# A change to a kernel

A Trainium2 kernel in raw Bass. Each change is traced through the code before it is run; then its result is given, and at the end why.

## The inputs

From the reference program:

~~~python
kernel_name = 'mk_flamingo_gated_d1_seqx_r8_f60df6'
~~~

The reference program's inputs, by name, type and shape:

~~~text
x: float32 [16, 100, 128]
ctx_1024: float32 [16, 1444, 128]
mask_BxS2_fk0: float32 [16, 1444]
g_xattn: float32 [1]
g_ffn: float32 [1]
L0_xattn_w_input: float32 [1, 128]
L0_xattn_dot_scale: float32 [128]
L0_ffn_W_router: float32 [8, 128]
L0_ffn_W_gate: float32 [8, 512, 128]
L0_ffn_W_up: float32 [8, 512, 128]
L0_ffn_W_down: float32 [8, 128, 512]
~~~

## The kernel

This version passes the check below. Parts that the changes do not touch are left out, as marked.

~~~python
from contextlib import ExitStack
import concourse.bass as bass
from concourse import mybir
ALU = mybir.AluOpType
ACT = mybir.ActivationFunctionType
F32 = mybir.dt.float32
F32R = mybir.dt.float32r
I32 = mybir.dt.int32
U32 = mybir.dt.uint32
X = mybir.AxisListType.X
P = 128
CHUNKS = 12
GROUPS = 3
GROUP = CHUNKS // GROUPS
RING = 4
LAG = 3
NEG = -1e30
LOWEST = -3.0e38
EPS = 1e-5
EULER = 2.718281828459045
def key_order(keys):
    full, extra = divmod(keys, CHUNKS)
# ... lines 23 to 29 stand in the diff
    B, Q, D = x.shape
    K = ctx.shape[1]
    E = w_router.shape[1]
    W = w_experts.shape[1]
    F = W // 3 // E
    FC = F // P
    UP, DOWN = E * F, 2 * E * F
    WC, DC = DOWN // B, E * F // B
    rows, starts = key_order(K)
    full = K // CHUNKS
# ... lines 40 to 58 stand in the diff
        def sem(name):
            return stack.enter_context(nc.semaphore(name))
        psum = stack.enter_context(nc.psum_tensor("psum", [P, 8, 512], F32))
        scores_ps = psum[:, 0:3, :].rearrange("p a n -> p (a n)")
        ring_ps = [psum[:, 3 + g, :] for g in range(GROUPS)]
        router_ps = psum[:, 6, :]
# ... lines 65 to 71 left out
        x_all = sb("x_all", [Q, B, D])
# ... lines 73 to 76 left out
        tanh_g = sb("tanh_g", [P, 2])
        wr_sb = sb("wr_sb", [P, E])
        w_raw = sb("w_raw", [P, 2, WC])
        w_hi = sb("w_hi", [P, DOWN], F32R)
        w_lo = sb("w_lo", [P, DOWN], F32R)
        w_down = sb("w_down", [P, E * F])
        ctx_sb = sb("ctx_sb", [P, RING, CHUNKS, D])
        ctxT = sb("ctxT", [P, K])
        scores = sb("scores", [P, K])
# ... lines 86 to 97 stand in the diff
        recip = sb("recip", [Q, 1])
        gain = sb("gain", [Q, 1])
        stats2 = sb("stats2", [Q, 2, 6])
        mv2 = sb("mv2", [Q, 2, 2])
        var2 = sb("var2", [Q, 2])
        rstd2 = sb("rstd2", [Q, 2])
        xn2 = sb("xn2", [Q, 2, D])
        xn2T = sb("xn2T", [P, Q])
# ... lines 106 to 112 stand in the diff
        tile_f = sb("tile_f", [Q, LATE, E])
        step_i = sb("step_i", [Q, LATE], I32)
        step_f = sb("step_f", [Q, LATE])
        region_i = sb("region_i", [Q, E + 1], I32)
        region = sb("region", [Q, E + 1])
# ... lines 118 to 120 left out
        before = sb("before", [Q, Q])
        ones = sb("ones", [Q, Q])
        eq = sb("eq", [Q, N, E])
# ... lines 124 to 130 stand in the diff
        idx = sb("idx", [Q, N])
        gap = sb("gap", [Q, N])
        ratio = sb("ratio", [Q, N])
        euler = sb("euler", [Q, N])
        den = sb("den", [Q, N])
        gate1 = sb("gate1", [Q, N])
# ... lines 137 to 139 left out
        earlier = sb("earlier", [Q, E, E])
# ... lines 141 to 145 left out
        rank_sb = sb("rank_sb", [Q, N + 1, E])
        slot = sb("slot", [Q, N, E])
        slot_f = sb("slot_f", [Q, N])
        slot_i = sb("slot_i", [Q, 2, B], U32)
# ... lines 150 to 152 left out
        tile_expert = sb("tile_expert", [Q, T], I32)
        tile_row = sb("tile_row", [Q, T], I32)
# ... lines 155 to 164 stand in the diff
        X_GROUPS = [(0, 1), (1, 4), (4, 8), (8, 12), (12, 16)]
# ... lines 166 to 174 left out
        down_loaded = sem("down_loaded")
# ... lines 176 to 179 left out
        empty_done = sem("empty_done")
        empty_stored = sem("empty_stored")
# ... lines 182 to 184 left out
        mv1_done = sem("mv1_done")
        var1_done = sem("var1_done")
        rstd1_done = sem("rstd1_done")
# ... lines 188 to 199 left out
        attn_raw = sem("attn_raw")
# ... lines 201 to 207 stand in the diff
        rstd2_done = sem("rstd2_done")
# ... lines 209 to 213 left out
        logits_done = sem("logits_done")
        route_step = sem("route_step")
        gap_done = sem("gap_done")
        ratio_done = sem("ratio_done")
        passed_done = sem("passed_done")
        rank_raw = sem("rank_raw")
        rank_done = sem("rank_done")
        placed = sem("placed")
# ... lines 222 to 227 stand in the diff
        rowT_hi_done = sem("rowT_hi_done")
# ... lines 229 to 232 left out
        dest_done = sem("dest_done")
        hidT_raw = sem("hidT_raw")
# ... lines 235 to 241 stand in the diff
                eng.wait_ge(semaphore, value)
        def apart(eng):
            eng.nop(nofuse=True)
        def over_tiles(eng, step, after=None):
# ... lines 246 to 249 left out
            with eng.Fori(0, (LOOP_END - LOOP) // RING) as i:
                for k in range(LOOP, LOOP + RING):
# ... lines 252 to 257 stand in the diff
            def load_x(g):
                b0, b1 = X_GROUPS[g]
                sp.dma_start(x_all[:, b0:b1, :], x[b0:b1, :, :].rearrange("b q d -> q b d")).then_inc(x_loaded[g], 16)
            def load_ctx(b):
# ... lines 262 to 264 left out
                sp.dma_start(ctx_sb[full:full + 1, s, 0:extra, :],
                             ctx[b, full * CHUNKS:K, :].rearrange("(p c) d -> p c d", p=1)).then_inc(ctx_loaded[s], 16)
            def load_mask(b):
                sp.dma_start(maskb[:, b % 2, :], mask_scaled[b, :].partition_broadcast(Q)).then_inc(mask_loaded[b % 2], 16)
# ... lines 269 to 281 stand in the diff
            sp.wait_ge(mask_scaled_done, 1)
            sp.dma_start(mask_scaled, mask_rows).then_inc(mask_stored, 16)
            load_x(1)
            load_ctx(1)
            sp.wait_ge(mask_stored, 16)
# ... lines 287 to 290 left out
            load_x(2)
# ... lines 292 to 298 stand in the diff
            for b in range(B - 2):
                sp.wait_ge(scores_done, b + 1)
                load_mask(b + 2)
                load_weights(b + 2)
# ... lines 303 to 316 stand in the diff
            def clear_tail(e):
# ... lines 318 to 327 stand in the diff
                    sp.wait_ge(late_ready, 1)
                if 2 * RING - 1 <= n < EARLY - 1:
                    for e in range(3 * (n - 2 * RING + 1), min(3 * (n - 2 * RING + 2), E)):
                        clear_tail(e)
            with sp.Fori(0, (LOOP_END - LOOP) // RING) as i:
                for k in range(LOOP, LOOP + RING):
# ... lines 334 to 344 stand in the diff
            def link(ins):
# ... lines 346 to 362 stand in the diff
                nc.gpsimd.memset(lower[:, :, :], 1.0)
                nc.gpsimd.memset(chosen[:, :, :, :], 0.0)
                nc.gpsimd.memset(passed[:, 0:1, :], 0.0)
                nc.gpsimd.memset(origin[:, E:E + 1], float(DUMMY))
                link(nc.gpsimd.memset(ones[:, :], 1.0))
                nc.gpsimd.affine_select(out=before[:, :], in_=before[:, :], compare_op=ALU.is_gt, fill=0.0,
                                        base=0, pattern=[[1, Q]], channel_multiplier=-1)
                nc.gpsimd.affine_select(out=lower[:, :, :], in_=lower[:, :, :], compare_op=ALU.is_gt, fill=0.0,
                                        base=0, pattern=[[1, E], [-1, E]], channel_multiplier=0)
                nc.gpsimd.iota(expert_i[:, :, :], pattern=[[0, N], [1, E]], base=-E, channel_multiplier=0)
# ... lines 373 to 380 stand in the diff
                nc.gpsimd.tensor_copy(tile_f[:, :, :], tile_i[:, :, :]).then_inc(tables_done, 1)
            def copy_pairs(b):
                pool.wait_ge(xn2_done, b + 1)
                apart(pool)
                nc.gpsimd.tensor_copy(pair_rows[:, b, :, 0:D],
                                      xn2[:, b % 2, :].unsqueeze(1).to_broadcast([Q, 2, D])).then_inc(pairs_done, 1)
            def split_weights(b):
                pool.wait_ge(w_hi_done, b + 1)
                apart(pool)
# ... lines 390 to 461 stand in the diff
            act.dma_start(ds_col[:, :], dot_scale.rearrange("(d o) -> d o", o=1)).then_inc(scale_loaded, 16)
# ... lines 463 to 514 left out
            def tile_step(i, k):
# ... lines 516 to 518 left out
                if k < T:
                    act.wait_ge(gate_up_raw, n + 1)
                    wait(act, hidden_done, n - 1)
                    nc.scalar.activation(silu[k % 2], gate_ps[k % 2], ACT.Silu).then_inc(silu_done, 1)
                if 0 <= k - 1 < T:
                    act.wait_ge(hidT_raw, n)
                    wait(act, y_raw, n - 2)
                    nc.scalar.activation(hidT[:, (k - 1) % 2, :], hidT_ps, ACT.Copy).then_inc(hidT_done, 1)
# ... lines 527 to 539 stand in the diff
            nc.vector.tensor_scalar(mask_rows, mask_rows, NEG, None, ALU.mult).then_inc(mask_scaled_done, 1)
            def statistics1(b):
                s = b % 2
                for g, (b0, b1) in enumerate(X_GROUPS):
                    if b == b0:
                        dve.wait_ge(x_loaded[g], 16)
# ... lines 546 to 556 stand in the diff
                n = group_start[g + 1] - group_start[g]
                nc.vector.tensor_scalar(ctxT[:, group_start[g]:group_start[g + 1]], ring_ps[g][:, 0:n],
                                        ds_col[:, 0:1], wi_col[:, 0:1], ALU.mult, ALU.add).then_inc(ctxT_dve, 1)
            def attention_gain(b):
                dve.wait_ge(probs_done, b + 1)
                nc.vector.reciprocal(recip[:, :], rowsum[:, b % RING:b % RING + 1]).then_inc(recip_done, 1)
                dve.wait_ge(recip_done, b + 1)
                nc.vector.tensor_scalar(gain[:, :], recip[:, :], tanh_g[0:Q, 0:1], None, ALU.mult).then_inc(gain_done, 1)
            def residual(b):
                dve.wait_ge(gain_done, b + 1)
                dve.wait_ge(attn_raw, b + 1)
# ... lines 568 to 583 left out
            def masked_max(b):
# ... lines 585 to 587 left out
                wait(dve, probs_done, b)
# ... lines 589 to 593 left out
                nc.vector.tensor_scalar(negmax[:, s], rowmax[:, s], -1.0, None, ALU.mult).then_inc(negmax_done, 1)
            def copy_logits(b):
                dve.wait_ge(logits_raw, b + 1)
                nc.vector.tensor_copy(logits[:, b, :], router_ps[0:Q, P:P + E]).then_inc(logits_done, 1)
            linked = [0]
            def link(ins):
# ... lines 600 to 662 stand in the diff
                if late:
                    link(nc.vector.tensor_tensor(ntiles[:, :], ntiles[:, :], early_tiles[:, :], ALU.subtract))
                link(nc.vector.tensor_tensor(earlier[:, :, :], lower[:, :, :],
                                             ntiles[:, :].unsqueeze(1).to_broadcast([Q, E, E]), ALU.mult))
                link(nc.vector.tensor_reduce(tile_start[:, :], earlier[:, :, :], axis=X, op=ALU.add))
# ... lines 668 to 686 left out
                if late:
                    link(nc.vector.tensor_tensor(tail_row[:, :], count, region[:, 0:E], ALU.add))
                nc.vector.tensor_scalar(tile_row[:, t0:t0 + nt], tile_at[:, 0:nt], float(DUMMY), None,
                                        ALU.min).then_inc(late_ready if late else early_ready, 1)
            def step(b):
# ... lines 692 to 701 stand in the diff
                    attention_gain(b - 1)
                if 0 <= b - 2 < B:
# ... lines 704 to 724 stand in the diff
            normalise1(0)
# ... lines 726 to 732 stand in the diff
            def rowT_low(i, k):
                n = i * RING + k
                dve.wait_ge(rowT_hi_done, n + 1)
                nc.vector.tensor_tensor(rowT_lo[:, k % 2, :], rowT_ps, rowT_hi[:, k % 2, :].bitcast(F32),
                                        ALU.subtract).then_inc(rowT_lo_done, 1)
            def tile_step(i, k):
                n = i * RING + k
                if k + 1 < T:
# ... lines 741 to 748 stand in the diff
                                                   in1=up_ps[k % 2], op0=ALU.mult, op1=ALU.mult).then_inc(hidden_done, 1)
# ... lines 750 to 768 stand in the diff
            def transpose_q(b):
                pe.wait_ge(xn_done, b + 1)
                nc.tensor.transpose(ring_ps[0][:, GROUP * Q:GROUP * Q + Q], xn[:, b % 2, :],
                                    identity[0:Q, 0:Q]).then_inc(qT_raw, 1)
            def transpose_ctx(b):
                s = b % RING
                pe.wait_ge(ctx_loaded[s], 32 * (b // RING + 1))
                for g in range(GROUPS):
# ... lines 777 to 784 left out
                    for c in range(g * GROUP, (g + 1) * GROUP):
                        at = starts[c] - group_start[g]
# ... lines 787 to 808 left out
            def attend(b):
                wait(pe, x2_done, b)
                for g in range(GROUPS):
                    pe.wait_ge(probsT_done, b * GROUPS + g + 1)
                    for c in range(g * GROUP, (g + 1) * GROUP):
                        last = nc.tensor.matmul(attn_ps[0:Q, 0:D], probsT[0:rows[c], c, :], ctx_sb[0:rows[c], b % RING, c, :],
                                                start=(c == 0), stop=(c == CHUNKS - 1))
                last.then_inc(attn_raw, 1)
            def transpose_xn2(b):
                wait(pe, logits_done, b)
                pe.wait_ge(xn2_done, b + 1)
                nc.tensor.transpose(router_ps[:, 0:Q], xn2[:, b % 2, :], identity[0:Q, 0:Q]).then_inc(xn2T_raw, 1)
            def route(b):
                if b == 0:
                    pe.wait_ge(small_loaded, 48)
# ... lines 824 to 855 stand in the diff
                if 0 <= b - 2 < B:
# ... lines 857 to 859 left out
            transpose_q(0)
# ... lines 861 to 868 stand in the diff
                wait(pe, rowT_lo_done, n)
                nc.tensor.transpose(rowT_ps, row_in[:, k % RING, 0:D], identity[:, :]).then_inc(rowT_raw, 1)
            def gate_up(i, k):
# ... lines 872 to 875 left out
                wait(pe, hidden_done, n - 1)
                for ps, col in ((gate_ps[o], 0), (up_ps[o], UP)):
# ... lines 878 to 880 left out
                    last = nc.tensor.matmul(ps, rowT_lo[:, o, :], hi, start=False, stop=True)
# ... lines 882 to 912 left out
            def between(n):
                if n == 0:
                    transpose_xn2(B - 1)
# ... lines 916 to 924 stand in the diff
_IN = ["x", "ctx", "mask", "g_xattn", "g_ffn", "w_input", "dot_scale", "w_router", "w_experts"]
def kernel(**inputs):
# ... lines 927 to 933 left out
    order = np.concatenate([np.arange(rows[c]) * CHUNKS + c for c in range(CHUNKS)])
    E, F, D = a["L0_ffn_W_gate"].shape
# ... lines 936 to 959 left out
~~~

## The check

Each version is built for the chip and then run in the instruction-level simulator with its race detector on. The run must end, and the outputs must be finite and agree with the reference within bounds. A version can fail by a data race, a semaphore race, a deadlock, NaN or inf, wrong values, a read of memory that it has not written, or a refusal by the build. The simulator fills memory that was never written with NaN and refuses most reads of bytes that still belong to an earlier tile. The race detector takes semaphore waits and drains, with what follows from them, as order. Queue order serves between TensorE's matmuls and transposes, except in the row-tile case below; on another engine it does not order a compute instruction's write after an earlier compute instruction's read, whatever the distance. It also counts as data races, when nothing orders them, two engines on one PSUM bank and 32-partition quadrant, reads included; two matmuls from different row tiles of one tiling mode into one bank and quadrant; and two Pool instructions in which different Q7 cores both read or both write the same 16 partitions, the cores being counted from each operand's start partition. A wait on an engine's compute instruction covers its earlier compute instructions. Most reads of SBUF or PSUM bytes last written under another tensor's name are refused, padding included.

## Change 1, to the kernel above

~~~diff
--- before.py
+++ after.py
@@ -23,7 +23,8 @@
     rows = [full + (c < extra) for c in range(CHUNKS)]
     starts = [sum(rows[:c]) for c in range(CHUNKS)]
     return rows, starts
-PART = 4
+PARTS = [(0, 4), (4, 8), (8, 12), (12, 14), (14, 16)]
+EARLY_PART = 2
 EARLY = 11
 REGION = 1728
 def build(nc, x, ctx, mask, g_xattn, g_ffn, w_input, dot_scale, w_router, w_experts, out):
@@ -40,19 +41,24 @@
     extra = K - full * CHUNKS
     group_start = [starts[g * GROUP] for g in range(GROUPS)] + [K]
     assert D == P and (GROUP + 1) * Q <= 512 and B % RING == 0 and F == 512
-    PARTS = B // PART
     TOKENS = B * Q
+    LAST = len(PARTS) - 1
+    SURE = PARTS[EARLY_PART][1] * Q
     T = (2 * TOKENS + E * (P - 1)) // P
     ROW = D + 2
     DUMMY = E * REGION
     LATE = T - EARLY
     LOOP, LOOP_END = 3 * RING, T - RING
     assert REGION >= TOKENS + P and REGION >= (TOKENS + P - 1) // P * P
-    assert EARLY * P <= 2 * TOKENS * (PARTS - 1) // PARTS - E * (P - 1) + P - 1
+    assert EARLY * P <= 2 * SURE - E * (P - 1) + P - 1 and PARTS[-1][1] == B
+    FLAT = TOKENS * D // P
+    CUTS = 4
+    CUT = FLAT // CUTS
     assert (LOOP_END - LOOP) % RING == 0 and EARLY < LOOP
     mask_scaled = nc.dram_tensor("mask_scaled", [B, K], F32).ap()
     slots = nc.dram_tensor("slots", [DUMMY + P, ROW], F32).ap()
-    acc = nc.dram_tensor("acc", [TOKENS + P, D], F32).ap()
+    x2 = nc.dram_tensor("x2", [TOKENS, D], F32).ap()
+    results = nc.dram_tensor("results", [2 * TOKENS + RING * P, D], F32).ap()
     with ExitStack() as stack:
         def sb(name, shape, dt=F32):
             return stack.enter_context(nc.sbuf_tensor(name, shape, dt))
@@ -86,12 +92,12 @@
         probs = sb("probs", [P, K])
         probsT = sb("probsT", [P, CHUNKS, Q])
         stats1 = sb("stats1", [Q, 2, 6])
-        mv1 = sb("mv1", [Q, 2, 2])
-        var1 = sb("var1", [Q, 2])
-        rstd1 = sb("rstd1", [Q, 2])
+        mv1 = sb("mv1", [Q, B, 2])
+        var1 = sb("var1", [Q, B])
+        rstd1 = sb("rstd1", [Q, B])
         xn = sb("xn", [Q, 2, D])
         qT = sb("qT", [P, 2, Q])
-        power = sb("power", [Q, 1])
+        power = sb("power", [Q, 4])
         rowmax = sb("rowmax", [Q, 2])
         negmax = sb("negmax", [Q, 2])
         rowsum = sb("rowsum", [Q, 4])
@@ -106,7 +112,7 @@
         logits = sb("logits", [Q, B, E])
         pair_rows = sb("pair_rows", [Q, B, 2, ROW])
         empty = sb("empty", [P, ROW])
-        N = PART
+        N = max(b1 - b0 for b0, b1 in PARTS)
         expert_i = sb("expert_i", [Q, N, E], I32)
         expert_m = sb("expert_m", [Q, N, E])
         tile_i = sb("tile_i", [Q, LATE, E], I32)
@@ -124,7 +130,7 @@
         first = sb("first", [Q, N, E])
         second = sb("second", [Q, N, E])
         rest = sb("rest", [Q, N, E])
-        chosen = sb("chosen", [Q, PARTS, N + 1, E])
+        chosen = sb("chosen", [Q, len(PARTS), N + 1, E])
         passed = sb("passed", [Q, B + 1, E])
         m1 = sb("m1", [Q, N])
         m2 = sb("m2", [Q, N])
@@ -155,10 +161,15 @@
         tail_row = sb("tail_row", [Q, E], I32)
         row_in = sb("row_in", [P, RING, ROW])
         dest = sb("dest", [P, RING], U32)
+        spare_i = sb("spare_i", [P, RING], I32)
+        spare = sb("spare", [P, RING])
+        pair_i = sb("pair_i", [Q, B, 2], I32)
         rowT_hi = sb("rowT_hi", [P, 2, P], F32R)
         rowT_lo = sb("rowT_lo", [P, 2, P], F32R)
         hidT = sb("hidT", [P, 2, F])
         y_sb = sb("y_sb", [P, RING, D])
+        ctx_flat = ctx_sb[:, :, :, :].rearrange("p r c d -> p (r c d)")
+        x2_sb, first_sb, second_sb = (ctx_flat[:, m * FLAT:(m + 1) * FLAT] for m in range(3))
         mask_rows = scores[0:B, :]
         silu = [probs[:, n * F:(n + 1) * F] for n in range(2)]
         hidden = [scores[:, n * F:(n + 1) * F] for n in range(2)]
@@ -201,7 +212,8 @@
         recip_done = sem("recip_done")
         gain_done = sem("gain_done")
         x2_done = sem("x2_done")
-        x2_stored = [sem(f"x2_stored{late}") for late in range(2)]
+        x2_stored = sem("x2_stored")
+        x2_loaded = sem("x2_loaded")
         stats2_done = sem("stats2_done")
         mv2_done = sem("mv2_done")
         var2_done = sem("var2_done")
@@ -222,6 +234,7 @@
         early_ready = sem("early_ready")
         late_ready = sem("late_ready")
         scattered = [sem(f"scattered{late}") for late in range(2)]
+        all_stored = sem("all_stored")
         tails_stored = sem("tails_stored")
         row_loaded = [sem(f"row_loaded{s}") for s in range(RING)]
         rowT_raw = sem("rowT_raw")
@@ -235,7 +248,11 @@
         hidT_done = sem("hidT_done")
         y_raw = sem("y_raw")
         y_done = sem("y_done")
-        y_added = [sem(f"y_added{s}") for s in range(RING)]
+        y_stored = [sem(f"y_stored{s}") for s in range(RING)]
+        first_loaded = [sem(f"first_loaded{m}") for m in range(CUTS)]
+        second_loaded = [sem(f"second_loaded{m}") for m in range(CUTS)]
+        first_added = sem("first_added")
+        second_added = sem("second_added")
         out_stored = sem("out_stored")
         def wait(eng, semaphore, value):
             if not isinstance(value, int) or value > 0:
@@ -252,6 +269,8 @@
                     step(i, k)
             for n in range(LOOP_END, T + 2):
                 step(0, n)
+        def flat(j):
+            return results[j * TOKENS:(j + 1) * TOKENS, :].rearrange("t d -> (t d)").rearrange("(p f) -> p f", p=P)
         block = stack.enter_context(nc.Block())
         @block.sync
         def _(sp):
@@ -269,13 +288,13 @@
             def load_weights(b):
                 wait(sp, w_lo_done, b - 1)
                 sp.dma_start(w_raw[:, b % 2, :], w_experts[:, b * WC:(b + 1) * WC]).then_inc(w_loaded[b % 2], 16)
-                sp.dma_start(w_down[:, b * DC:(b + 1) * DC],
-                             w_experts[:, DOWN + b * DC:DOWN + (b + 1) * DC]).then_inc(down_loaded, 16)
-            def store_x2(p):
-                b0, b1 = p * PART, (p + 1) * PART
+            def load_down(m):
+                at, n = m * E * F // 4, E * F // 4
+                sp.dma_start(w_down[:, at:at + n], w_experts[:, DOWN + at:DOWN + at + n]).then_inc(down_loaded, 16)
+            def store_x2(b0, b1):
                 sp.wait_ge(x2_done, b1)
-                sp.dma_start(acc[b0 * Q:b1 * Q, :].rearrange("(b q) d -> q b d", q=Q),
-                             x_all[:, b0:b1, :]).then_inc(x2_stored[p == PARTS - 1], 16)
+                sp.dma_start(x2[b0 * Q:b1 * Q, :].rearrange("(b q) d -> q b d", q=Q),
+                             x_all[:, b0:b1, :]).then_inc(x2_stored, 16)
             sp.dma_start(mask_rows, mask).then_inc(mask_raw, 16)
             load_x(0)
             load_ctx(0)
@@ -292,7 +311,6 @@
             load_weights(1)
             sp.wait_ge(empty_done, 1)
             sp.dma_start(slots[DUMMY:DUMMY + P, :], empty[:, :]).then_inc(empty_stored, 16)
-            sp.dma_start(acc[TOKENS:TOKENS + P, :], empty[:, 0:D]).then_inc(empty_stored, 16)
             load_ctx(3)
             load_x(3)
             load_x(4)
@@ -303,14 +321,16 @@
                 if b + RING < B:
                     sp.wait_ge(attn_raw, b + 1)
                     load_ctx(b + RING)
-                if b % PART == 0 and b > 0:
-                    store_x2(b // PART - 1)
+                if b == 8:
+                    store_x2(0, 8)
+                if b >= 10:
+                    load_down(b - 10)
             def load_rows(i, k):
                 n = i * RING + k
                 if k == EARLY:
                     sp.wait_ge(tails_stored, 16 * E)
-                    sp.wait_ge(empty_stored, 32)
-                    sp.wait_ge(scattered[1], 16 * 2 * PART)
+                    sp.wait_ge(empty_stored, 16)
+                    sp.wait_ge(scattered[1], 16 * 2 * (B - PARTS[EARLY_PART][1]))
                 wait(sp, hidden_done, n - RING + 1)
                 at = sp.value_load(tile_row[0:1, bass.ds(n, 1)], min_val=0, max_val=DUMMY)
                 sp.dma_start(row_in[:, k % RING, :], slots[bass.ds(at, P), :]).then_inc(row_loaded[k % RING], 16)
@@ -318,10 +338,10 @@
                 at = sp.value_load(tail_row[0:1, e:e + 1], min_val=0, max_val=DUMMY)
                 sp.dma_start(slots[bass.ds(at, P), :], empty[:, :]).then_inc(tails_stored, 16)
             sp.wait_ge(early_ready, 1)
-            sp.wait_ge(scattered[0], 16 * 2 * PART * (PARTS - 1))
+            sp.wait_ge(scattered[0], 16 * 2 * PARTS[EARLY_PART][1])
             for n in range(RING):
                 load_rows(0, n)
-            store_x2(PARTS - 1)
+            store_x2(8, B)
             for n in range(RING, LOOP):
                 load_rows(0, n)
                 if n == 2 * RING - 1:
@@ -334,11 +354,18 @@
                     load_rows(i, k)
             for n in range(LOOP_END, T):
                 load_rows(0, n)
+            sp.wait_ge(x2_stored, 32)
+            sp.wait_ge(attn_raw, B)
+            sp.dma_start(x2_sb, x2.rearrange("t d -> (t d)").rearrange("(p f) -> p f", p=P)).then_inc(x2_loaded, 16)
             for s in range(RING):
-                sp.wait_ge(y_added[s], 16 * (T // RING))
-            sp.dma_start(out.rearrange("b q d -> (b q d)").rearrange("(p f) -> p f", p=P // 2),
-                         acc[0:TOKENS, :].rearrange("t d -> (t d)").rearrange("(p f) -> p f", p=P // 2)).then_inc(out_stored, 16)
-            sp.wait_ge(out_stored, 16)
+                sp.wait_ge(y_stored[s], 16 * (T // RING))
+            for m in range(CUTS):
+                sp.dma_start(first_sb[:, m * CUT:(m + 1) * CUT], flat(0)[:, m * CUT:(m + 1) * CUT]).then_inc(first_loaded[m], 16)
+            for m in range(CUTS):
+                sp.wait_ge(second_added, m + 1)
+                sp.dma_start(out.rearrange("b q d -> (b q d)").rearrange("(p f) -> p f", p=P)[:, m * CUT:(m + 1) * CUT],
+                             x2_sb[:, m * CUT:(m + 1) * CUT]).then_inc(out_stored, 16)
+            sp.wait_ge(out_stored, 16 * CUTS)
         @block.gpsimd
         def _(pool):
             made = [0]
@@ -346,17 +373,19 @@
                 made[0] += 1
                 ins.then_inc(setup, 1)
                 pool.wait_ge(setup, made[0])
-            def inverse_root(b, mv, var, rstd, mv_done, var_done, rstd_done):
+            def root1(b0, b1):
+                pool.wait_ge(mv1_done, b1)
+                apart(pool)
+                nc.gpsimd.tensor_scalar(var1[:, b0:b1], mv1[:, b0:b1, 1], EPS, None, ALU.add).then_inc(var1_done, b1 - b0)
+                pool.wait_ge(var1_done, b1)
+                nc.gpsimd.tensor_tensor(rstd1[:, b0:b1], var1[:, b0:b1], power[:, 0:b1 - b0], ALU.pow).then_inc(rstd1_done, b1 - b0)
+            def root2(b):
                 s = b % 2
-                pool.wait_ge(mv_done, b + 1)
+                pool.wait_ge(mv2_done, b + 1)
                 apart(pool)
-                nc.gpsimd.tensor_scalar(var[:, s:s + 1], mv[:, s, 1:2], EPS, None, ALU.add).then_inc(var_done, 1)
-                pool.wait_ge(var_done, b + 1)
-                nc.gpsimd.tensor_tensor(rstd[:, s:s + 1], var[:, s:s + 1], power[:, :], ALU.pow).then_inc(rstd_done, 1)
-            def root1(b):
-                inverse_root(b, mv1, var1, rstd1, mv1_done, var1_done, rstd1_done)
-            def root2(b):
-                inverse_root(b, mv2, var2, rstd2, mv2_done, var2_done, rstd2_done)
+                nc.gpsimd.tensor_scalar(var2[:, s:s + 1], mv2[:, s, 1:2], EPS, None, ALU.add).then_inc(var2_done, 1)
+                pool.wait_ge(var2_done, b + 1)
+                nc.gpsimd.tensor_tensor(rstd2[:, s:s + 1], var2[:, s:s + 1], power[:, 0:1], ALU.pow).then_inc(rstd2_done, 1)
             def tables():
                 nc.gpsimd.memset(euler[:, :], EULER)
                 nc.gpsimd.memset(before[:, :], 1.0)
@@ -373,8 +402,10 @@
                 nc.gpsimd.iota(tile_i[:, :, :], pattern=[[1, LATE], [0, E]], base=0, channel_multiplier=0)
                 nc.gpsimd.iota(step_i[:, :], pattern=[[P, LATE]], base=0, channel_multiplier=0)
                 nc.gpsimd.iota(region_i[:, :], pattern=[[REGION, E + 1]], base=0, channel_multiplier=0)
-                link(nc.gpsimd.iota(pair_rows[:, :, :, D + 1:D + 2].bitcast(I32), pattern=[[Q, B], [0, 2], [0, 1]],
-                                    base=0, channel_multiplier=1))
+                nc.gpsimd.iota(spare_i[:, :], pattern=[[P, RING]], base=2 * TOKENS, channel_multiplier=1)
+                link(nc.gpsimd.iota(pair_i[:, :, :], pattern=[[Q, B], [TOKENS, 2]], base=0, channel_multiplier=1))
+                nc.gpsimd.tensor_copy(spare[:, :], spare_i[:, :])
+                nc.gpsimd.tensor_copy(pair_rows[:, :, :, D + 1], pair_i[:, :, :])
                 nc.gpsimd.tensor_copy(expert_m[:, :, :], expert_i[:, :, :])
                 nc.gpsimd.tensor_copy(step_f[:, :], step_i[:, :])
                 nc.gpsimd.tensor_copy(region[:, :], region_i[:, :])
@@ -390,72 +421,72 @@
                 nc.gpsimd.tensor_tensor(w_lo[:, b * WC:(b + 1) * WC], w_raw[:, b % 2, :],
                                         w_hi[:, b * WC:(b + 1) * WC].bitcast(F32), ALU.subtract).then_inc(w_lo_done, 1)
             def ratios(p):
+                n = PARTS[p][1] - PARTS[p][0]
                 pool.wait_ge(gap_done, p + 1)
-                nc.gpsimd.tensor_tensor(ratio[:, :], euler[:, :], gap[:, :], ALU.pow).then_inc(ratio_done, 1)
-            def scatter(p, j, b):
-                nc.gpsimd.indirect_dma_start(slots, bass.IndirectOffsetOnAxis(ap=slot_i[:, j, b:b + 1], axis=0),
-                                             pair_rows[:, b, j, :], None).then_inc(scattered[p == PARTS - 1], 16)
-            def scatter_part(p, first_pair, last_pair):
-                if first_pair == 0:
-                    pool.wait_ge(placed, p + 1)
-                for m in range(first_pair, last_pair):
-                    scatter(p, m % 2, p * PART + m // 2)
+                nc.gpsimd.tensor_tensor(ratio[:, 0:n], euler[:, 0:n], gap[:, 0:n], ALU.pow).then_inc(ratio_done, 1)
+            def scatter(b):
+                for j in range(2):
+                    nc.gpsimd.indirect_dma_start(slots, bass.IndirectOffsetOnAxis(ap=slot_i[:, j, b:b + 1], axis=0),
+                                                 pair_rows[:, b, j, :], None).then_inc(scattered[b >= PARTS[EARLY_PART][1]], 16)
             nc.gpsimd.memset(power[:, :], -0.5)
             link(nc.gpsimd.memset(identity[:, :], 0.0))
             nc.gpsimd.affine_select(out=identity[:, :], in_=identity[:, :], compare_op=ALU.not_equal, fill=1.0,
                                     base=0, pattern=[[-1, P]], channel_multiplier=1).then_inc(identity_done, 1)
-            root1(0)
+            root1(0, 1)
             link(nc.gpsimd.memset(empty[:, :], 0.0))
-            nc.gpsimd.iota(empty[:, D + 1:D + 2].bitcast(I32), pattern=[[1, 1]], base=TOKENS,
-                           channel_multiplier=1).then_inc(empty_done, 1)
-            root1(1)
+            nc.gpsimd.memset(empty[:, D + 1:D + 2], float(4 * TOKENS)).then_inc(empty_done, 1)
+            root1(1, 4)
             tables()
             for b in range(B + 1):
+                if b == 2 or b == 6 or b == 10:
+                    root1(b + 2, b + 6)
                 if 0 <= b - 2:
                     root2(b - 2)
                     copy_pairs(b - 2)
-                if b == 8 or b == 9:
-                    scatter_part(0, 4 * (b - 8), 4 * (b - 7))
-                if 12 <= b < 14:
-                    scatter_part(1, 4 * (b - 12), 4 * (b - 11))
-                if b == 15:
-                    scatter_part(2, 0, 5)
-                if b == 16:
-                    scatter_part(2, 5, 8)
                 if b < B:
                     split_weights(b)
-                if b + 2 < B:
-                    root1(b + 2)
-                if b == 6 or b == 10 or b == 13:
-                    ratios({6: 0, 10: 1, 13: 2}[b])
+                if b == 6 or b == 10:
+                    ratios((b - 6) // 4)
+                if b == 13:
+                    ratios(2)
+                if b == 15:
+                    ratios(3)
+                if b == 8 or b == 12 or b == 15:
+                    pool.wait_ge(placed, {8: 1, 12: 2, 15: 3}[b])
+                if 8 <= b < 12:
+                    scatter(b - 8)
+                if 12 <= b < 14:
+                    scatter(2 * b - 20)
+                    scatter(2 * b - 19)
+                if b >= 15:
+                    scatter(2 * b - 22)
+                    scatter(2 * b - 21)
             root2(B - 1)
             copy_pairs(B - 1)
-            def add_result(i, k):
+            def scatter_result(i, k):
                 n = i * RING + k
                 s = k % RING
-                if k == 0:
-                    pool.wait_ge(x2_stored[0], 16 * (PARTS - 1))
-                    pool.wait_ge(empty_stored, 32)
-                if k == EARLY:
-                    pool.wait_ge(x2_stored[1], 16)
-                if k > 0:
-                    pool.wait_ge(y_added[(k - 1) % RING], i * 16 + 16 * ((k - 1) // RING + 1))
                 pool.wait_ge(y_done, n + 1)
                 pool.wait_ge(dest_done, n + 1)
                 apart(pool)
-                nc.gpsimd.indirect_dma_start(acc, bass.IndirectOffsetOnAxis(ap=dest[:, s:s + 1], axis=0),
-                                             y_sb[:, s, :], None, compute_op=ALU.add).then_inc(y_added[s], 16)
+                nc.gpsimd.indirect_dma_start(results, bass.IndirectOffsetOnAxis(ap=dest[:, s:s + 1], axis=0),
+                                             y_sb[:, s, :], None).then_inc(y_stored[s], 16)
+            pool.wait_ge(placed, 4)
+            scatter(12)
+            scatter(13)
             for n in range(LOOP):
-                add_result(0, n)
+                scatter_result(0, n)
                 if n == 1:
-                    ratios(PARTS - 1)
+                    ratios(LAST)
                 if n == 3:
-                    scatter_part(PARTS - 1, 0, 2 * PART)
+                    pool.wait_ge(placed, LAST + 1)
+                    scatter(14)
+                    scatter(15)
             with pool.Fori(0, (LOOP_END - LOOP) // RING) as i:
                 for k in range(LOOP, LOOP + RING):
-                    add_result(i, k)
+                    scatter_result(i, k)
             for n in range(LOOP_END, T):
-                add_result(0, n)
+                scatter_result(0, n)
         @block.scalar
         def _(act):
             act.dma_start(wi_col[:, :], w_input.rearrange("o d -> d o")).then_inc(scale_loaded, 16)
@@ -527,13 +558,17 @@
                 if k - 2 >= 0:
                     s = (k - 2) % RING
                     act.wait_ge(y_raw, n - 1)
-                    wait(act, y_added[s], i * 16 + 16 * ((k - 2) // RING))
+                    wait(act, y_stored[s], i * 16 + 16 * ((k - 2) // RING))
                     nc.scalar.activation(y_sb[:, s, :], y_ps, ACT.Copy).then_inc(y_done, 1)
             def between(n):
                 if n == 0:
                     copy_xn2T(B - 1)
             rowT_high(0, 0)
             over_tiles(act, tile_step, between)
+            for s in range(RING):
+                act.wait_ge(y_stored[s], 16 * (T // RING))
+            for m in range(CUTS):
+                act.dma_start(second_sb[:, m * CUT:(m + 1) * CUT], flat(1)[:, m * CUT:(m + 1) * CUT]).then_inc(second_loaded[m], 16)
         @block.vector
         def _(dve):
             dve.wait_ge(mask_raw, 16)
@@ -546,11 +581,11 @@
                 nc.vector.bn_stats(stats1[:, s, :], x_all[:, b, :]).then_inc(stats1_done, 1)
                 dve.wait_ge(stats1_done, b + 1)
                 apart(dve)
-                nc.vector.bn_aggr(mv1[:, s, :], stats1[:, s, :]).then_inc(mv1_done, 1)
+                nc.vector.bn_aggr(mv1[:, b, :], stats1[:, s, :]).then_inc(mv1_done, 1)
             def normalise1(b):
                 s = b % 2
                 dve.wait_ge(rstd1_done, b + 1)
-                nc.vector.tensor_scalar(xn[:, s, :], x_all[:, b, :], mv1[:, s, 0:1], rstd1[:, s:s + 1],
+                nc.vector.tensor_scalar(xn[:, s, :], x_all[:, b, :], mv1[:, b, 0:1], rstd1[:, b:b + 1],
                                         ALU.subtract, ALU.mult).then_inc(xn_done, 1)
             def ctxT_rest(b, g):
                 dve.wait_ge(ctxT_raw, b * GROUPS + g + 1)
@@ -600,63 +635,67 @@
                 linked[0] += 1
                 ins.then_inc(route_step, 1)
                 dve.wait_ge(route_step, linked[0])
-            def wide(a):
-                return a[:, :].unsqueeze(2).to_broadcast([Q, N, E])
-            def pick(values, top, choice):
-                link(nc.vector.tensor_reduce(top[:, :], values, axis=X, op=ALU.max))
-                link(nc.vector.tensor_tensor(eq[:, :, :], values, wide(top), ALU.is_equal))
-                link(nc.vector.tensor_tensor(eq[:, :, :], eq[:, :, :], expert_m[:, :, :], ALU.mult))
-                link(nc.vector.tensor_reduce(idx[:, :], eq[:, :, :], axis=X, op=ALU.min))
-                link(nc.vector.tensor_tensor(choice[:, :, :], expert_m[:, :, :], wide(idx), ALU.is_equal))
+            def wide(a, n):
+                return a[:, 0:n].unsqueeze(2).to_broadcast([Q, n, E])
+            def pick(n, values, top, choice):
+                link(nc.vector.tensor_reduce(top[:, 0:n], values, axis=X, op=ALU.max))
+                link(nc.vector.tensor_tensor(eq[:, 0:n, :], values, wide(top, n), ALU.is_equal))
+                link(nc.vector.tensor_tensor(eq[:, 0:n, :], eq[:, 0:n, :], expert_m[:, 0:n, :], ALU.mult))
+                link(nc.vector.tensor_reduce(idx[:, 0:n], eq[:, 0:n, :], axis=X, op=ALU.min))
+                link(nc.vector.tensor_tensor(choice[:, 0:n, :], expert_m[:, 0:n, :], wide(idx, n), ALU.is_equal))
             def choose_first(p):
-                part = logits[:, p * PART:(p + 1) * PART, :]
-                dve.wait_ge(logits_done, (p + 1) * PART)
+                b0, b1 = PARTS[p]
+                n = b1 - b0
+                part = logits[:, b0:b1, :]
+                dve.wait_ge(logits_done, b1)
                 if p == 0:
                     dve.wait_ge(tables_done, 1)
-                pick(part, m1, first)
-                link(nc.vector.scalar_tensor_tensor(out=rest[:, :, :], in0=first[:, :, :], scalar=LOWEST, in1=part,
+                pick(n, part, m1, first)
+                link(nc.vector.scalar_tensor_tensor(out=rest[:, 0:n, :], in0=first[:, 0:n, :], scalar=LOWEST, in1=part,
                                                     op0=ALU.mult, op1=ALU.add))
             def choose_second(p):
-                pick(rest[:, :, :], m2, second)
-                nc.vector.tensor_tensor(gap[:, :], m2[:, :], m1[:, :], ALU.subtract).then_inc(gap_done, 1)
-                link(nc.vector.tensor_tensor(chosen[:, p, 0:N, :], first[:, :, :], second[:, :, :], ALU.add))
-                for n in range(N):
-                    b = p * PART + n
-                    add = nc.vector.tensor_tensor(passed[:, b + 1, :], passed[:, b, :], chosen[:, p, n, :], ALU.add)
-                    if n < N - 1:
+                b0, b1 = PARTS[p]
+                n = b1 - b0
+                pick(n, rest[:, 0:n, :], m2, second)
+                nc.vector.tensor_tensor(gap[:, 0:n], m2[:, 0:n], m1[:, 0:n], ALU.subtract).then_inc(gap_done, 1)
+                link(nc.vector.tensor_tensor(chosen[:, p, 0:n, :], first[:, 0:n, :], second[:, 0:n, :], ALU.add))
+                for m in range(n):
+                    add = nc.vector.tensor_tensor(passed[:, b0 + m + 1, :], passed[:, b0 + m, :], chosen[:, p, m, :], ALU.add)
+                    if m < n - 1:
                         link(add)
                     else:
                         add.then_inc(passed_done, 1)
                 dve.wait_ge(passed_done, p + 1)
             def copy_rank(p):
+                n = PARTS[p][1] - PARTS[p][0]
                 dve.wait_ge(rank_raw, p + 1)
-                nc.vector.tensor_copy(rank_sb[:, :, :], router_ps[0:Q, 2 * P:2 * P + (N + 1) * E].rearrange("q (b e) -> q b e", e=E)
+                nc.vector.tensor_copy(rank_sb[:, 0:n + 1, :],
+                                      router_ps[0:Q, 2 * P:2 * P + (n + 1) * E].rearrange("q (b e) -> q b e", e=E)
                                       ).then_inc(rank_done, 1)
             def place(p):
-                b0, b1 = p * PART, (p + 1) * PART
+                b0, b1 = PARTS[p]
+                n = b1 - b0
+                dve.wait_ge(rank_done, p + 1)
+                link(nc.vector.tensor_tensor(slot[:, 0:n, :], rank_sb[:, 0:n, :],
+                                             region[:, 0:E].unsqueeze(1).to_broadcast([Q, n, E]), ALU.add))
+                for j, choice in enumerate((first, second)):
+                    link(nc.vector.tensor_tensor(eq[:, 0:n, :], choice[:, 0:n, :], slot[:, 0:n, :], ALU.mult))
+                    link(nc.vector.tensor_reduce(slot_f[:, 0:n], eq[:, 0:n, :], axis=X, op=ALU.add))
+                    link(nc.vector.tensor_copy(slot_i[:, j, b0:b1], slot_f[:, 0:n]))
                 dve.wait_ge(ratio_done, p + 1)
-                link(nc.vector.tensor_scalar(den[:, :], ratio[:, :], 1.0, None, ALU.add))
-                link(nc.vector.reciprocal(gate1[:, :], den[:, :]))
-                link(nc.vector.tensor_scalar(pair_rows[:, b0:b1, 0, D:D + 1], gate1[:, :].unsqueeze(2), tanh_g[0:Q, 1:2], None, ALU.mult))
-                link(nc.vector.scalar_tensor_tensor(out=pair_rows[:, b0:b1, 1, D:D + 1], in0=gate1[:, :].unsqueeze(2),
-                                                    scalar=tanh_g[0:Q, 1:2], in1=ratio[:, :].unsqueeze(2),
-                                                    op0=ALU.mult, op1=ALU.mult))
-                dve.wait_ge(rank_done, p + 1)
-                link(nc.vector.tensor_tensor(slot[:, :, :], rank_sb[:, 0:N, :],
-                                             region[:, 0:E].unsqueeze(1).to_broadcast([Q, N, E]), ALU.add))
-                for j, choice in enumerate((first, second)):
-                    link(nc.vector.tensor_tensor(eq[:, :, :], choice[:, :, :], slot[:, :, :], ALU.mult))
-                    link(nc.vector.tensor_reduce(slot_f[:, :], eq[:, :, :], axis=X, op=ALU.add))
-                    move = nc.vector.tensor_copy(slot_i[:, j, b0:b1], slot_f[:, :])
-                    if j == 0:
-                        link(move)
+                link(nc.vector.tensor_scalar(den[:, 0:n], ratio[:, 0:n], 1.0, None, ALU.add))
+                link(nc.vector.reciprocal(gate1[:, 0:n], den[:, 0:n]))
+                link(nc.vector.tensor_scalar(pair_rows[:, b0:b1, 0, D:D + 1], gate1[:, 0:n].unsqueeze(2), tanh_g[0:Q, 1:2], None, ALU.mult))
                 dve.wait_ge(pairs_done, b1)
-                move.then_inc(placed, 1)
+                nc.vector.scalar_tensor_tensor(out=pair_rows[:, b0:b1, 1, D:D + 1], in0=gate1[:, 0:n].unsqueeze(2),
+                                               scalar=tanh_g[0:Q, 1:2], in1=ratio[:, 0:n].unsqueeze(2),
+                                               op0=ALU.mult, op1=ALU.mult).then_inc(placed, 1)
                 dve.wait_ge(placed, p + 1)
             def tile_tables(late):
                 nt = LATE if late else EARLY
                 t0 = EARLY if late else 0
-                count = rank_sb[:, N, :]
+                last = PARTS[LAST if late else EARLY_PART]
+                count = rank_sb[:, last[1] - last[0], :]
                 link(nc.vector.tensor_scalar(count_i[:, :], count, float(P - 1) if late else 0.0, None, ALU.add))
                 link(nc.vector.tensor_scalar(ntiles_i[:, :], count_i[:, :], 7, None, ALU.logical_shift_right))
                 link(nc.vector.tensor_copy(ntiles[:, :], ntiles_i[:, :]))
@@ -692,10 +731,6 @@
                 if 0 <= b - 2 < B:
                     residual(b - 2)
                     statistics2(b - 2)
-                if b == 7:
-                    copy_rank(0)
-                if b == 11:
-                    copy_rank(1)
                 if b + 1 < B:
                     normalise1(b + 1)
                 if 0 <= b - 1 < B:
@@ -704,21 +739,31 @@
                     normalise2(b - 2)
                 if b < B:
                     masked_max(b)
-                if b == 14:
-                    copy_rank(2)
+                if b == 7 or b == 11:
+                    copy_rank((b - 7) // 4)
+                if b == 14 or b == 16:
+                    copy_rank(b // 2 - 5)
                 if b + 1 < B:
                     ctxT_rest(b + 1, 1)
                     ctxT_rest(b + 1, 2)
-                if b + 2 < B:
-                    statistics1(b + 2)
+                if b < 2:
+                    statistics1(2 * b + 4)
+                    statistics1(2 * b + 5)
+                if 8 <= b + 6 < B:
+                    statistics1(b + 6)
                 if 0 <= b - 2 < B:
                     copy_logits(b - 2)
-                if b == 6 or b == 10 or b == 13:
-                    p = {6: 0, 10: 1, 13: 2}[b]
-                    choose_first(p)
-                    choose_second(p)
-                if b == 7 or b == 11 or b == 14:
-                    place({7: 0, 11: 1, 14: 2}[b])
+                if b == 5 or b == 9:
+                    choose_first((b - 5) // 4)
+                if b == 6 or b == 10:
+                    choose_second((b - 6) // 4)
+                if b == 7 or b == 11:
+                    place((b - 7) // 4)
+                if b == 13 or b == 15:
+                    choose_first(b // 2 - 4)
+                    choose_second(b // 2 - 4)
+                if b == 14 or b == 16:
+                    place(b // 2 - 5)
                 if b == 14:
                     tile_tables(False)
             statistics1(0)
@@ -726,7 +771,8 @@
             dve.wait_ge(scale_loaded, 32)
             ctxT_rest(0, 1)
             ctxT_rest(0, 2)
-            statistics1(1)
+            for b in range(1, 4):
+                statistics1(b)
             dve.wait_ge(tanh_done, 1)
             for b in range(B + 1):
                 step(b)
@@ -741,8 +787,8 @@
                     rowT_low(i, k + 1)
                 if k < T:
                     s = k % RING
-                    wait(dve, y_added[s], i * 16 + 16 * (k // RING))
-                    nc.vector.tensor_copy(dest[:, s:s + 1], row_in[:, s, D + 1:D + 2].bitcast(U32)).then_inc(dest_done, 1)
+                    wait(dve, y_stored[s], i * 16 + 16 * (k // RING))
+                    nc.vector.tensor_tensor(dest[:, s:s + 1], row_in[:, s, D + 1:D + 2], spare[:, s:s + 1], ALU.min).then_inc(dest_done, 1)
                     dve.wait_ge(silu_done, n + 1)
                     wait(dve, hidT_raw, n - 1)
                     nc.vector.scalar_tensor_tensor(out=hidden[k % 2], in0=silu[k % 2], scalar=row_in[:, s, D:D + 1],
@@ -750,19 +796,29 @@
             def between(n):
                 if n == 1:
                     copy_logits(B - 1)
-                    choose_first(PARTS - 1)
+                    choose_first(LAST)
                 if n == 2:
-                    choose_second(PARTS - 1)
+                    choose_second(LAST)
                 if n == 4:
-                    copy_rank(PARTS - 1)
-                    place(PARTS - 1)
+                    copy_rank(LAST)
+                    place(LAST)
                 if n == 5:
                     tile_tables(True)
+            def add_results(m):
+                cut = slice(m * CUT, (m + 1) * CUT)
+                dve.wait_ge(first_loaded[m], 16)
+                nc.vector.tensor_tensor(x2_sb[:, cut], x2_sb[:, cut], first_sb[:, cut], ALU.add).then_inc(first_added, 1)
+                dve.wait_ge(second_loaded[m], 16)
+                dve.wait_ge(first_added, m + 1)
+                nc.vector.tensor_tensor(x2_sb[:, cut], x2_sb[:, cut], second_sb[:, cut], ALU.add).then_inc(second_added, 1)
             rowT_low(0, 0)
             residual(B - 1)
             statistics2(B - 1)
             normalise2(B - 1)
             over_tiles(dve, tile_step, between)
+            dve.wait_ge(x2_loaded, 16)
+            for m in range(CUTS):
+                add_results(m)
         @block.tensor
         def _(pe):
             pe.wait_ge(identity_done, 1)
@@ -824,32 +880,34 @@
                 pe.wait_ge(xn2T_done, b + 1)
                 nc.tensor.matmul(router_ps[0:Q, P:P + E], xn2T[:, :], wr_sb[:, :], start=True, stop=True).then_inc(logits_raw, 1)
             def ranks(p, logits_out):
+                b0, b1 = PARTS[p]
+                n = b1 - b0
                 pe.wait_ge(logits_done, logits_out)
                 pe.wait_ge(passed_done, p + 1)
                 at = 2 * P
-                end = at + (N + 1) * E
-                nc.tensor.matmul(router_ps[0:Q, at:end], before[:, :], chosen[:, p, :, :].rearrange("q b e -> q (b e)"),
+                end = at + (n + 1) * E
+                nc.tensor.matmul(router_ps[0:Q, at:end], before[:, :], chosen[:, p, 0:n + 1, :].rearrange("q b e -> q (b e)"),
                                  start=True, stop=False)
                 nc.tensor.matmul(router_ps[0:Q, at:end], ones[:, :],
-                                 passed[:, p * PART:p * PART + N + 1, :].rearrange("q b e -> q (b e)"),
+                                 passed[:, b0:b1 + 1, :].rearrange("q b e -> q (b e)"),
                                  start=False, stop=True).then_inc(rank_raw, 1)
             def step(b):
                 if b < B:
                     score(b)
-                if b == 14:
-                    ranks(2, 12)
+                if b == 7 or b == 11:
+                    ranks((b - 7) // 4, b - 2)
+                if b == 14 or b == 16:
+                    ranks(b // 2 - 5, b - 2)
                 if 0 <= b - 1 < B:
                     transpose_probs(b - 1, b + 1 < B)
                 elif b == 0:
                     pe.wait_ge(ctxT_act, 1)
                     transpose_q(1)
                 if 0 <= b - 2 < B:
-                    if b == 7:
-                        pe.wait_ge(rank_done, 1)
-                    if b == 11:
-                        pe.wait_ge(rank_done, 2)
-                    if b == 14:
-                        pe.wait_ge(rank_done, 3)
+                    if b == 7 or b == 11:
+                        pe.wait_ge(rank_done, (b - 3) // 4)
+                    if b == 14 or b == 16:
+                        pe.wait_ge(rank_done, b // 2 - 4)
                     transpose_xn2(b - 2)
                 if b + 1 < B:
                     transpose_ctx(b + 1)
@@ -861,8 +919,6 @@
             transpose_ctx(0)
             for b in range(B + 1):
                 step(b)
-                if b == 6 or b == 10:
-                    ranks(b // PART - 1, b - 1)
             def transpose_rows(i, k):
                 n = i * RING + k
                 pe.wait_ge(row_loaded[k % RING], i * 16 + 16 * (k // RING + 1))
@@ -916,9 +972,9 @@
                 if n == 1:
                     route(B - 1)
                 if n == 3:
-                    ranks(PARTS - 1, B)
+                    ranks(LAST, B)
             pe.wait_ge(w_lo_done, B)
-            pe.wait_ge(down_loaded, 16 * B)
+            pe.wait_ge(down_loaded, 16 * 4)
             pe.wait_ge(early_ready, 1)
             transpose_rows(0, 0)
             over_tiles(pe, tile_step, between)
~~~

### Trace

1. The diff, in order.
- Constants: `PARTS` becomes five ranges, with `EARLY_PART = 2`; `SURE`, `FLAT`, `CUTS` and `CUT` are new. DRAM `acc` becomes `x2` and `results`.
- SBUF: `mv1`, `var1`, `rstd1` get one slot per batch; `power` is 4 wide; `chosen` is resized; `spare_i`, `spare`, `pair_i` are new; `x2_sb`, `first_sb`, `second_sb` are views of `ctx_sb`.
- Semaphores: `x2_stored`, `x2_loaded`, `all_stored`, `y_stored`, `first_loaded`, `second_loaded`, `first_added`, `second_added`.
- SP: `load_down` in quarters, two x2 stores, a new tail for the output.
- Pool: batched `root1`, float indices, moved scatters, `scatter_result` without accumulation.
- ACT: slot waits renamed, plus final loads of `second_sb`.
- DVE: part lengths, moved statistics, routing and rank copies, `dest` by a min, final adds.
- PE: `ranks` moved into steps 7, 11, 14, 16; `down_loaded` waits for 64.

2. Sizes. The asserts `REGION >= TOKENS + P` and `(GROUP + 1) * Q <= 512` allow Q up to 100; the constant 1728 = 1600 + 128 fits Q = 100, TOKENS = 1600. The early assert is 1408 <= 2400 - 127E + 127, which E = 8 satisfies, with the same 2400 as before. Then T = 32, LOOP 12 to 28, 8 tiles per ring slot, FLAT = 1600, CUT = 400. Three views take 4800 of the 6144 floats of `ctx_sb`. SBUF growth is under 1 KiB, and the full total cannot be formed from the printed lines.

3. Does `bn_stats` overwrite `stats1` while an older `bn_aggr` still reads it? `statistics1(1)`, `(2)`, `(3)` now run without a `normalise1` between them. `bn_stats(3)` writes slot 1, last read by `bn_aggr(1)`. Before it, `statistics1(2)` executes `dve.wait_ge(stats1_done, b + 1)`, met by `bn_stats(2)`, which was issued after `bn_aggr(1)`. A wait on a compute instruction covers its engine's earlier compute instructions, so the read is over. The same holds for `bn_stats(4)` by value 4, and up to batch 15.

4. `root1` batches (0,1), (1,4), (4,8), (8,12), (12,16). DVE's statistics reach 3 before its loop, 5 and 7 in steps 0 and 1, then one per step, 15 in step 9. Pool step 2 needs 8 (DVE step 1), step 6 needs 12 (step 5), step 10 needs 16 (step 9). `normalise1(4)`, `(8)`, `(12)` run in DVE steps 3, 7, 11, after those Pool steps. No circle. `power[:, :]` is written before `link(... identity ...)`, whose wait covers it.

5. `then_inc(rstd1_done, b1 - b0)` adds 3 or 4 by a compute instruction. The Trainium skill's overview page, "Trainium Kernel Development and Optimization", says compute semaphores increment by 1. Whether the builder enforces that for a larger count is not shown. The values 1, 4, 8, 12, 16 satisfy every wait of the form `>= b + 1`, and only one instruction can produce each. This stays a small build risk.

6. X loads. Group 2 is now needed in DVE step 0. `load_x(2)` is issued ahead of `sp.wait_ge(empty_done, 1)`. `empty_done` follows only `root1(0, 1)`, so groups 3 and 4 follow too. Lines 287 to 290 are left out.

7. Routing times. `choose_first(0)` in DVE step 5 waits for four logits, and `copy_logits(3)` is in the same step just above. Steps 9, 13 and 15 give 8, 12 and 14. `choose_second` signals gaps in 6, 10, 13, 15; Pool's ratios are in the same numbered steps. `place(3)` in step 16 needs `pairs_done` 14, from Pool step 15. `place` now waits for `rank_done` before `ratio_done`; both were produced without it. Rewriting `gap` follows the earlier place's ratio wait; rewriting `ratio` follows a later gap signal, issued after the previous `place`.

8. PE and bank 6. At b = 7, `ranks(0, 5)` waits for `logits_done` 5, the last logits matmul issued, so DVE has finished reading the bank. `xn2T_done` was waited for in `route`. Then `rank_done` 1 is waited for before `transpose_xn2(5)`. At 11, 14, 16 the pairs are (9; 2), (12; 3), (14; 4). Does it block? DVE's `copy_rank` comes after `masked_max(7)`, whose `score(7)` precedes `ranks` on PE; `passed_done` 1 comes from DVE step 6. At b = 16 there is no score or max, and `passed_done` 4 comes from step 15. The final pair uses `ranks(LAST, B)`. No cycle in the printed lines.

9. Short parts. For n = 2, `chosen[:, p, 0:3, :]` has row 2 still zero from the memset, and `passed[:, b0:b1 + 1]` has three rows. The count is `rank_sb[:, last[1] - last[0], :]`, index 4 at the early table and 2 at the late one. The reads of `rank_sb` are linked before the next copy. PSUM columns end at 256 + 40, inside the bank.

10. Scatters to `slots`. Pool steps 8 to 11 scatter 0 to 3, 12 scatters 4 and 5, 13 scatters 6 and 7, 15 scatters 8 and 9, 16 scatters 10 and 11, then 12 and 13 after `placed` 4, then 14 and 15 after `placed` 5. `scattered[0]` totals 384, `scattered[1]` totals 128; both waits ask for the full total. The last write of `place`, the second gate column, carries `placed`, and the slot copies before it are linked. The index column is written in `tables` before `tables_done`, which DVE waited for.

11. Destination values. `pair_i` is 100b + q + 1600j, below 3200. Padding carries 6400, and min with `spare` = 3200 + 128s + p selects a private row, below 3712. All are exact in fp32. `spare` has 128 partitions and is ready through `tables_done`. Both min inputs start in partition 0, and the write to uint32 is in SBUF.

12. Could concurrent result scatters overlap? Up to four are in flight. Real rows occur once each; spare rows are distinct by ring slot. Slot s is reused only after `wait(act, y_stored[s], ...)` and DVE's wait at 16·(n//4). Trip i = 0, k = 12 gives 48, the last tile 31 gives 112. Every token has two distinct choices, so `results[0:3200]` is fully written, and distinct rows for all scatters in flight remove the need for the old serial waits.

13. The tail. `x2_sb` is loaded after `x2_stored` 32 and `attn_raw` 16, so no PE read of `ctx_sb` remains. `first_sb` follows on SP. ACT writes `second_sb` with only `y_stored` waits; those scatters follow `y_done`, then `y_raw`, then all earlier PE instructions, `attend(15)` included. Each cut has its own load semaphores. The second add waits for `first_added` m + 1, and the store waits for `second_added`. `out_stored` is waited for only at its full 64. Elements match: 1600·128 = 128·1600 for both halves and `out`.

14. `store_x2(0, 8)` waits for `x2_done` 8, which `attn_raw` 9 in the same trip (for `load_ctx(12)`) already implies through `attend`'s wait. `load_down` runs for b = 10 to 13, four quarters of 1024 columns; PE waits for 64. `empty_stored` drops to one DMA and the wait drops to 16.

15. Weighing: no ordering, coverage or count fault was found. The riskiest new access is the reuse of `ctx_sb` for the results, closed by `sp.wait_ge(attn_raw, B)` and, on ACT, by `act.wait_ge(y_stored[s], 16 * (T // RING))`. What remains is the multi-count compute increment and the left-out lines. The forecast is that the version passes.

Verdict before the run: it passes the check (chance of passing: 85 in 100).

### Result

The version passed the check. It also gave the right result on a Trainium2 chip.

## Why change 1 passed

A near version failed with a data race:

~~~text
RaceCondition: Single-core race (core 0)
WRITE(results) without proper synchronization with prior op WRITE(results) that updates y_stored3 to 48, but this WRITE only waited on y_stored3 >= 32. Both are SDMA packets (numbered per (queue, engine) ring, over the whole run, in the order their producers registered them): prior is packet #43 on SWDGE queue 0 (qPoolDynamic) engine 15; current is packet #45 on SWDGE queue 0 (qPoolDynamic) engine 0: different SDMA engines of one queue, and nothing but a waited semaphore orders packets across engines. Remedy: wait the earlier DMA's semaphore before issuing the later one, or keep every packet o [cut]
[cut]
~~~

From that version to this one:

~~~diff
--- before.py
+++ after.py
@@ -59,5 +59,5 @@
     slots = nc.dram_tensor("slots", [DUMMY + P, ROW], F32).ap()
     x2 = nc.dram_tensor("x2", [TOKENS, D], F32).ap()
-    results = nc.dram_tensor("results", [2 * TOKENS + P, D], F32).ap()
+    results = nc.dram_tensor("results", [2 * TOKENS + RING * P, D], F32).ap()
     with ExitStack() as stack:
         def sb(name, shape, dt=F32):
@@ -162,4 +162,7 @@
         row_in = sb("row_in", [P, RING, ROW])
         dest = sb("dest", [P, RING], U32)
+        spare_i = sb("spare_i", [P, RING], I32)
+        spare = sb("spare", [P, RING])
+        pair_i = sb("pair_i", [Q, B, 2], I32)
         rowT_hi = sb("rowT_hi", [P, 2, P], F32R)
         rowT_lo = sb("rowT_lo", [P, 2, P], F32R)
@@ -400,6 +403,8 @@
                 nc.gpsimd.iota(step_i[:, :], pattern=[[P, LATE]], base=0, channel_multiplier=0)
                 nc.gpsimd.iota(region_i[:, :], pattern=[[REGION, E + 1]], base=0, channel_multiplier=0)
-                link(nc.gpsimd.iota(pair_rows[:, :, :, D + 1:D + 2].bitcast(I32), pattern=[[Q, B], [TOKENS, 2], [0, 1]],
-                                    base=0, channel_multiplier=1))
+                nc.gpsimd.iota(spare_i[:, :], pattern=[[P, RING]], base=2 * TOKENS, channel_multiplier=1)
+                link(nc.gpsimd.iota(pair_i[:, :, :], pattern=[[Q, B], [TOKENS, 2]], base=0, channel_multiplier=1))
+                nc.gpsimd.tensor_copy(spare[:, :], spare_i[:, :])
+                nc.gpsimd.tensor_copy(pair_rows[:, :, :, D + 1], pair_i[:, :, :])
                 nc.gpsimd.tensor_copy(expert_m[:, :, :], expert_i[:, :, :])
                 nc.gpsimd.tensor_copy(step_f[:, :], step_i[:, :])
@@ -430,6 +435,5 @@
             root1(0, 1)
             link(nc.gpsimd.memset(empty[:, :], 0.0))
-            nc.gpsimd.iota(empty[:, D + 1:D + 2].bitcast(I32), pattern=[[1, 1]], base=2 * TOKENS,
-                           channel_multiplier=1).then_inc(empty_done, 1)
+            nc.gpsimd.memset(empty[:, D + 1:D + 2], float(4 * TOKENS)).then_inc(empty_done, 1)
             root1(1, 4)
             tables()
@@ -785,5 +789,5 @@
                     s = k % RING
                     wait(dve, y_stored[s], i * 16 + 16 * (k // RING))
-                    nc.vector.tensor_copy(dest[:, s:s + 1], row_in[:, s, D + 1:D + 2].bitcast(U32)).then_inc(dest_done, 1)
+                    nc.vector.tensor_tensor(dest[:, s:s + 1], row_in[:, s, D + 1:D + 2], spare[:, s:s + 1], ALU.min).then_inc(dest_done, 1)
                     dve.wait_ge(silu_done, n + 1)
                     wait(dve, hidT_raw, n - 1)
~~~

The easiest place to break was the dropped serial wait. The old kernel waited on `y_added[(k - 1) % RING]` before each accumulating scatter; now up to four scatters into `results` are in flight.

Real pairs have distinct rows through `pattern=[[Q, B], [TOKENS, 2]]`, but padding must not share rows either. In the near version every padding row carried 2·TOKENS plus its partition in `empty`, so padding of different tiles could name the same `results` row. Its message shows this: a WRITE(results) whose prior brings y_stored3 to 48 (tile 11) met a write that had waited only for 32. The later tile is not named; likely 12, 13 or 14, since tile 15 waits for 48.

Here padding carries `float(4 * TOKENS)` = 6400, and `ALU.min` with `spare[:, s:s + 1]` turns it into 3200 + 128s + p. `results` grew to `2 * TOKENS + RING * P` = 3712 rows to hold them. Different ring slots never meet. Reuse of one slot is ordered by `wait(dve, y_stored[s], ...)` and the same wait on ACT.

The deciding rule is in the message, and the Trainium skill's DMA page agrees: nothing but a waited semaphore orders packets across engines.

The trace in hindsight. The forecast was right. Steps 11 and 12 decided it: rows below 3200 for real pairs, private spare rows up to 3711 for padding, and slot reuse after `y_stored` 48 at tile 12 and 112 at tile 31. Step 15 named the reuse of `ctx_sb` as riskiest, while the near version broke on the padding rows. The result settles step 5's doubt: `then_inc(rstd1_done, b1 - b0)` by 3 or 4 is built and gave right results on the chip. It also settles step 2's unformed space total. Step 6 rested in part on left-out lines.

To carry over. When serial waits between indirect scatters are removed, check that padding rows as well as real rows have distinct destinations across all scatters in flight, and that each reuse of a padding row waits for the full semaphore count of its earlier writer.
